# A change to a kernel

A Trainium2 kernel in raw Bass. Each change is traced through the code before it is run; then its result is given, and at the end why.

## The inputs

From the reference program:

~~~python
kernel_name = 'mk_gnn_resnorm_d4_gnn_r8_2a2450'
~~~

The reference program's inputs, by name, type and shape:

~~~text
x: float32 [3750, 128]
src: int32 [123750]
dst: int32 [123750]
edge_attr_10: float32 [123750, 10]
edge_attr_4: float32 [123750, 4]
edge_type_32: int32 [123750]
edge_weight: float32 [123750]
edge_weight1: float32 [123750, 1]
node_vec1: float32 [3750, 1]
L0_gnn_basis1: float32 [8, 128, 128]
L0_gnn_coeff1: float32 [32, 8]
L0_gnn_bias1: float32 [128]
L0_gnn_basis2: float32 [8, 128, 128]
L0_gnn_coeff2: float32 [32, 8]
L0_gnn_bias2: float32 [128]
L1_gnn_weight: float32 [128, 128]
L1_gnn_bias: float32 [128]
L2_gnn_W1: float32 [128, 128]
L2_gnn_as1: float32 [8, 16]
L2_gnn_ad1: float32 [8, 16]
L2_gnn_b1: float32 [128]
L2_gnn_W2: float32 [128, 128]
L2_gnn_as2: float32 [8, 16]
L2_gnn_ad2: float32 [8, 16]
L2_gnn_b2: float32 [128]
L3_gnn_W_sc0: float32 [32, 32]
L3_gnn_W_sc1: float32 [32, 32]
L3_gnn_W_l10: float32 [32, 32]
L3_gnn_W_l11: float32 [32, 32]
L3_gnn_W_l20: float32 [64, 32]
L3_gnn_W_l21: float32 [64, 32]
L3_gnn_W_fc1: float32 [10, 100]
L3_gnn_W_fc2: float32 [100, 128]
~~~

## The kernel

This version passes the check below. Parts that the changes do not touch are left out, as marked.

~~~python
from contextlib import ExitStack, contextmanager
import math
import concourse.bass as bass
from concourse import mybir
F32 = mybir.dt.float32
BF16 = mybir.dt.bfloat16
F16 = mybir.dt.float16
I32 = mybir.dt.int32
ALU = mybir.AluOpType
ACT = mybir.ActivationFunctionType
AX_X = mybir.AxisListType.X
DVE_ENGINE = mybir.EngineType.DVE
P = 128
N, E, D = 3750, 123750, 128
REL, BASES = 32, 8
HEADS, CH = 8, 16
# ... lines 17 to 37 left out
UNIT = 3
# ... lines 39 to 50 left out
BANKS = 6
# ... lines 52 to 82 left out
    def sb(name, shape, dt):
        return ctx.enter_context(nc.sbuf_tensor(f"{tag}_{name}", shape, dt))
# ... lines 85 to 93 left out
    env.ident = env.keep("ident", [P, P], F32)
    env.ident_bf = env.keep("ident_bf", [P, P], BF16)
    env.iota_bf = env.keep("iota_bf", [P, P], BF16)
    env.iota_row = env.keep("iota_row", [P, P], F32)
    env.above = env.keep("above", [P, P], F32)
    env.below = env.keep("below", [P, P], F32)
    env.ones = env.keep("ones", [P, P], F32)
    env.tile_mask = env.keep("tile_mask", [P, SLOT_BUFS], F32)
    env.head_mask = env.keep("head_mask", [P, HEADS], F32)
    env.head_sel = env.keep("head_sel", [P, HEADS], F32)
    env.head_sel_t = env.keep("head_sel_t", [HEADS, P], F32)
    env.head_rows = env.keep("head_rows", [P, P], F32)
    env.tile_sel = env.keep("tile_sel", [P, SLOT_BUFS], F32)
    env.other_tile = env.keep("other_tile", [P, SLOT_BUFS], F32)
    env.first_idx = env.keep("first_idx", [P, FIRSTS], I32)
    env.x = env.keep("x", [P, BLKS + 1, D], F32)
    env.stats = env.keep("stats", [P, BLKS, 6], F32)
    env.mean = env.keep("mean", [P, BLKS], F32)
    env.spread = env.keep("spread", [P, BLKS], F32)
    env.rstd = env.keep("rstd", [P, BLKS], F32)
    env.shift = env.keep("shift", [P, BLKS], F32)
    env.eps = env.keep("eps", [P, 1], F32)
# ... lines 116 to 119 left out
        sb, ps = stage_memory(nc, ctx, "setup")
# ... lines 121 to 186 left out
def sort_edges(env, inp, dst, records, relation_layers, weights_dram, table):
    nc = env.nc
    with ExitStack() as ctx:
        sb, ps = stage_memory(nc, ctx, "sort")
# ... lines 191 to 203 left out
        place_edges(env, records, lo_rows, weights_dram, table, parts)
def one_hots(dve, to, values, digits):
    wide = values.rearrange("p (q i) -> p q i", i=4).unsqueeze(2).to_broadcast(list(to.shape))
    return dve.tensor_tensor(to, wide, digits.unsqueeze(1).to_broadcast(list(to.shape)), ALU.is_equal)
def count_edges(env, inp, dst, records, layers, lo_rows, parts):
# ... lines 209 to 218 left out
    with ExitStack() as ctx:
        sb, ps = stage_memory(nc, ctx, "count")
        ints = {n: sb(f"{n}_i", [P, EC], I32) for n in ("src", "typ")}
        floats = {n: sb(f"{n}_in", [P, EC], F32) for n in ("w", "w1")}
# ... lines 223 to 252 left out
        def _(sp):
# ... lines 254 to 275 left out
            load_lanes(sp, floats["w1"], inp["edge_weight1"].rearrange("e o -> (e o)"), s["loaded"])
# ... lines 277 to 297 left out
        def _(dve):
# ... lines 299 to 301 left out
            for name in ("w", "w1"):
# ... lines 303 to 363 left out
        def _(act):
# ... lines 365 to 375 left out
            act.copy(recs[:, :, R_W1], floats["w1"][:, :])
# ... lines 377 to 397 left out
def place_edges(env, records, lo_rows, weights_dram, table, parts):
# ... lines 399 to 408 left out
    with ExitStack() as ctx:
        sb, ps = stage_memory(nc, ctx, "place")
# ... lines 411 to 440 left out
        table_rows = table.rearrange("(n h r) f -> n h (r f)", h=2, r=REL // 2)
# ... lines 442 to 485 left out
        def _(dve):
            def find_hots(b):
                j = b % 2
                now = slice(b * SB, (b + 1) * SB)
                wide = lo_wide[:, b % lo_bufs, :, :]
# ... lines 491 to 493 left out
                dve.tensor_tensor(hot_lo_t[:, j, :, :], wide, lane.unsqueeze(2).to_broadcast([P, SB, P]), ALU.is_equal)
                for k in range(SB):
                    op = dve.scalar_tensor_tensor(earlier[:, j, k, :], wide[:, k, :], lo_f32[:, b * SB + k:b * SB + k + 1], above,
# ... lines 497 to 646 left out
    env.rel_bias = keep("rel_bias", [P, 1])
    env.gcn_w = keep("gcn_w", [P, D])
    env.gcn_bias = keep("gcn_bias", [P, D])
    env.gat_w = [keep(f"gat_w{k}", [P, TABLE_WIDTH]) for k in range(2)]
    env.gat_bias1 = keep("gat_bias1", [P, 1])
    env.gat_bias2 = keep("gat_bias2", [P, D])
    env.attr = keep("attr", [P, BLKS])
    env.wy = keep("wy", [P, D])
    env.w_out = keep("w_out", [P, 4, D])
    env.fc1 = keep("fc1", [8 * LEN, 8, HID])
    env.w2 = keep("w2", [HID, D + 2 * MUL])
class ReloadAndPrepare(Beside):
    WEIGHTS_AT, X_AT, X_STEP = 140, 90, 4
    def __init__(self, env, inp, records, weights_dram, weights, acc):
        self.env, self.inp, self.records, self.weights_dram, self.weights, self.acc = env, inp, records, weights_dram, weights, acc
    def memory(self, sb, ps):
        env = self.env
# ... lines 664 to 679 left out
        env, inp, s = self.env, self.inp, self.s
# ... lines 681 to 720 left out
    def act(self, act):
        env, s = self.env, self.s
        def weigh(c):
            own = slice(c * PIECE, (c + 1) * PIECE)
            act.wait_ge(self.got[c % 3], 16 * (c // 3 + 1))
            act.copy(env.w1[:, own], self.rec[:, c % 3, :, R_W1])
# ... lines 727 to 754 left out
        env, s = self.env, self.s
# ... lines 756 to 782 left out
    def take(self, dve, c):
        env, s, rec = self.env, self.s, self.rec[:, c % 3, :, :]
        own = slice(c * PIECE, (c + 1) * PIECE)
        dve.wait_ge(self.got[c % 3], 16 * (c // 3 + 1))
        dve.tensor_copy(env.tab_idx[:, own], rec[:, :, R_TAB]).then_inc(s["indexed"], 1)
# ... lines 788 to 793 left out
    def clear(self, dve, acc):
        env, s = self.env, self.s
# ... lines 796 to 804 left out
        for t, fill in ((env.src_idx, 0), (env.tab_idx, 0), (env.dst_rel, 200.0), (env.w, 0.0), (env.w1, 0.0), (env.start, 0.0)):
# ... lines 806 to 808 left out
        env, s = self.env, self.s
# ... lines 810 to 833 left out
def second_table(env, weights, table, hidden, bias, hidden_rows, bases):
# ... lines 835 to 837 left out
    with ExitStack() as ctx:
        sb, ps = stage_memory(nc, ctx, "table2")
# ... lines 840 to 850 left out
        rows = table.rearrange("(n r) f -> n (r f)", r=REL)
# ... lines 852 to 930 left out
def gather_rows(pool, env, table, idx, bufs, landed, free, free_at, count=TILES):
    depth = bufs.shape[1]
    for t in range(count):
        if t >= depth:
            pool.wait_ge(free, free_at(t - depth + 1))
        pool.indirect_dma_start(bufs[:, t % depth, :], None, table,
# ... lines 937 to 950 left out
class ByBases(Beside):
# ... lines 952 to 955 left out
        self.env, self.basis_in, self.coeff_in = env, inp["L0_gnn_basis2"], inp["L0_gnn_coeff2"]
# ... lines 957 to 992 left out
    def clear(self, dve, acc):
        dve.memset(self.coeff[:, :], 0.0).then_inc(self.s["zeroed"], 1)
        dve.tensor_scalar(self.kind_i[:, :], self.env.tab_idx[:, self.FIRST:self.tiles[-1] + 1:self.STEP], REL - 1, None,
# ... lines 996 to 1008 left out
        return q if rest == 0 and 0 <= q < self.QUADS else None
    def pe_at(self, pe, t):
        s = self.s
        n, q = self.turned_at(t, self.TURN), self.quad_at(t, self.KIND)
        if n is not None:
            pe.wait_ge(s["kept"], self.turn_no["rows", n])
            pe.transpose(self.turn_ps[:, 0:P], self.stash(n), self.env.ident[:, :]).then_inc(s["turned"], 1)
        if q is not None:
            pe.wait_ge(s["kinds_made"], q + 1)
            pe.wait_ge(s["kept"], self.turn_no["kinds", q])
            pe.transpose(self.turn_ps[:, P:2 * P], self.kinds[:, :], self.env.ident[:, :]).then_inc(s["turned"], 1)
        q = self.quad_at(t, self.MIX)
        if q is not None:
            if q == 0:
                pe.wait_ge(s["loaded"], 16 * 5)
            pe.wait_ge(s["kept"], self.turn_no["mix", q])
            pe.matmul(self.turn_ps[:, 2 * P:2 * P + 4 * BASES], self.kinds_t[:, :], self.coeff[:, :], start=True,
                      stop=True).then_inc(s["turned"], 1)
        n = self.turned_at(t, self.MULTIPLY)
        if n is not None:
            pe.wait_ge(s["kept"], self.turn_no["rows", n] + 1)
            pe.wait_ge(s["weighed_dve"], n)
            pe.wait_ge(s["weighed_act"], n)
            for j in range(2):
                mm = pe.matmul(self.made_ps[j][:, :], self.rows_t[:, :], self.basis[:, 4 * j:4 * j + 4, :].rearrange("d b f -> d (b f)"),
                               start=True, stop=True)
            mm.then_inc(s["made"], 1)
    def dve_at(self, dve, t):
        s = self.s
        q, n = self.quad_at(t, self.KIND_MADE), self.turned_at(t, self.WEIGH)
        if q is not None:
            dve.tensor_tensor(self.kinds[:, :].rearrange("p (k r) -> p k r", r=REL), over_columns(self.kind[:, 4 * q:4 * q + 4], REL),
                              over_rows(self.env.iota_row[:, 0:REL], 4), ALU.is_equal).then_inc(s["kinds_made"], 1)
        if n is not None:
            dve.wait_ge(s["kept"], self.turn_no["mix", n // 4] + 1)
            dve.wait_ge(s["made"], n + 1)
            for b in range(2):
                dve.tensor_scalar(self.halves[:, b, :], self.made_by(b), self.share_of(n, b), None, ALU.mult)
            dve.drain()
            for b in range(2):
                last = dve.scalar_tensor_tensor(self.parts[:, b, :], self.made_by(2 + b), self.share_of(n, 2 + b), self.halves[:, b, :],
                                                ALU.mult, ALU.add)
            last.then_inc(s["weighed_dve"], 1)
    def act(self, act):
        s, multiplied = self.s, self.env.sig("sum_multiplied")
        for t in range(USED):
            n, q = self.turned_at(t, self.TURN), self.quad_at(t, self.KIND)
            if n is not None:
                act.wait_ge(s["turned"], self.turn_no["rows", n] + 1)
                act.copy(self.rows_t[:, :], self.turn_ps[:, 0:P]).then_inc(s["kept"], 1)
            if q is not None:
                act.wait_ge(s["turned"], self.turn_no["kinds", q] + 1)
                act.copy(self.kinds_t[:, :], self.turn_ps[:, P:2 * P]).then_inc(s["kept"], 1)
            q = self.quad_at(t, self.MIX)
            if q is not None:
                act.wait_ge(s["turned"], self.turn_no["mix", q] + 1)
                act.copy(self.share[:, q % 2, :], self.turn_ps[:, 2 * P:2 * P + 4 * BASES]).then_inc(s["kept"], 1)
            n = self.turned_at(t, self.MULTIPLY)
            if n is not None:
                act.wait_ge(s["kept"], self.turn_no["mix", n // 4] + 1)
                act.wait_ge(s["made"], n + 1)
                if n:
                    act.wait_ge(multiplied.sem, multiplied.at(self.tiles[n - 1] + 1))
                for b in range(4, BASES):
                    last = act.activation(self.parts[:, b - 2, :], self.made_by(b), ACT.Identity, scale=self.share_of(n, b))
                last.then_inc(s["weighed_act"], 1)
    def parts_of(self, pe, t):
        n = self.tiles.index(t)
        pe.wait_ge(self.s["weighed_dve"], n + 1)
        pe.wait_ge(self.s["weighed_act"], n + 1)
        return [self.parts[:, k, :] for k in range(self.PARTS)]
def sum_over_slots(env, tag, idx, table, weight, acc, degree=False, beside=None, banks=BANKS, stream=0, bases=None):
    nc = env.nc
    parts = 2 if degree else 1
    depth = 6
    beside = beside or Beside()
    with ExitStack() as ctx:
        sb, ps = stage_memory(nc, ctx, tag)
        rows = sb("rows", [P, depth, D], F32)
        hot = sb("hot", [P, HOTS, P], F32)
# ... lines 1089 to 1095 stand in the diff
        s = {n: v.sem for n, v in sig.items()}
        v = {n: v.at for n, v in sig.items()}
        beside.memory(sb, ps)
        digits = beside.digits(ps)
        early = bases.tiles if bases else ()
        def gathered(t):
            return len([u for u in range(t % depth, t + 1, depth) if u not in early])
        block = ctx.enter_context(nc.Block(no_gpsimd_drain=True))
        @block.sync
        def _(sp):
            beside.sync(sp)
        @block.gpsimd
        def _(pool):
            for t in range(USED):
                beside.pool_at(pool, t)
                if t in early:
                    continue
                if t >= depth:
                    pool.wait_ge(s["multiplied"], v["multiplied"](t - depth + 1))
                pool.indirect_dma_start(rows[:, t % depth, :], None, table, bass.IndirectOffsetOnAxis(ap=idx[:, t:t + 1], axis=0)
                                        ).then_inc(landed[t % depth].sem, 16)
        @block.scalar
        def _(act):
            beside.act(act)
        @block.vector
        def _(dve):
# ... lines 1122 to 1134 stand in the diff
            for t in range(USED):
                at = t + LEAD
                if t == 0 or at % SLOT_BUFS == 0:
                    starts = window_starts(env, at // SLOT_BUFS)
                if t + HOTS - 1 < USED:
                    build(t + HOTS - 1)
                dve.wait_ge(s["multiplied"], v["multiplied"](t + 1))
                dve.wait_ge(s["added"], v["added"](t + banks))
                window = acc[:, :, bass.ds(starts[at % SLOT_BUFS], P)]
                dve.tensor_tensor(window, window, sums[t % banks][:, 0:parts * P].rearrange("p (a n) -> p a n", a=parts),
                                  ALU.add).then_inc(s["added"], 1)
                beside.dve_at(dve, t)
        @block.tensor
        def _(pe):
            beside.pe_first(pe)
            for t in range(USED):
                beside.pe_at(pe, t)
                bank = sums[t % banks]
                if t in early:
                    tile_rows = bases.parts_of(pe, t)
                else:
                    pe.wait_ge(landed[t % depth].sem, landed[t % depth].at(16 * gathered(t)))
                    tile_rows = [rows[:, t % depth, :]]
                pe.wait_ge(s["hot_ready"], v["hot_ready"](t + 1))
                pe.wait_ge(s["added"], v["added"](t + 1))
                if degree:
                    pe.matmul(bank[0:1, P:2 * P], env.ones[:, 0:1], hot[:, t % HOTS, :], start=True, stop=True)
# ... lines 1162 to 1169 stand in the diff
            landed[k].passed(16 * len([t for t in range(k, USED, depth) if t not in early]))
def unit_blocks(u):
    return range(u * UNIT, (u + 1) * UNIT)
def find_spread(dve, env, own):
    (even_mean, even_m2), (odd_mean, odd_m2) = ((env.stats[:, own, k + 1], env.stats[:, own, k + 2]) for k in (0, 3))
    dve.tensor_tensor(env.spread[:, own], even_mean, odd_mean, ALU.subtract)
    dve.tensor_tensor(env.mean[:, own], even_mean, odd_mean, ALU.add)
    dve.tensor_tensor(env.rstd[:, own], even_m2, odd_m2, ALU.add)
    dve.drain()
    dve.scalar_tensor_tensor(env.spread[:, own], env.spread[:, own], 0.25, env.spread[:, own], ALU.mult, ALU.mult)
    dve.drain()
    return dve.scalar_tensor_tensor(env.rstd[:, own], env.rstd[:, own], 1.0 / D, env.spread[:, own], ALU.mult, ALU.add)
def find_shift(dve, env, own):
    dve.reciprocal(env.rstd[:, own], env.rstd[:, own])
    dve.drain()
    return dve.scalar_tensor_tensor(env.shift[:, own], env.mean[:, own], -0.5, env.rstd[:, own], ALU.mult, ALU.mult)
class Finish:
    updates = True
    def memory(self, sb, ps, spare):
        pass
    def pe_first(self, pe):
        pass
    def dve_first(self, dve):
        pass
    def act_first(self, act):
        pass
    def produce(self, pe, to, blk):
        pass
    def update(self, dve, u, made):
        pass
def finish_layer(env, tag, how, table, weights=None, width=None, scale=None):
    nc = env.nc
    with ExitStack() as ctx:
        sb, ps = stage_memory(nc, ctx, tag)
        made = [ps(f"made{j}", [P, 512], F32) for j in range(4)]
        turn = [ps(f"turn{j}", [P, 512], F32) for j in range(2)]
        out = [ps(f"out{j}", [P, 512], F32) for j in range(2)]
        x_t = sb("x_t", [P, 2, UNIT * P], F32)
        rows = sb("rows", [P, BLKS, width], F32) if weights is not None else None
        how.memory(sb, ps, out[1])
        s = {n: env.sig(f"{tag}_{n}").sem for n in (
            "made", "freed", "measured", "rooted", "shifted", "normed", "normed_last", "turned", "kept", "applied", "taken", "taken_dve", "stored")}
        block = ctx.enter_context(nc.Block(no_gpsimd_drain=True))
        freed = s["freed" if how.updates else "normed"]
        taken_by_dve = [u for u in range(UNITS) if u >= UNITS - 2 or (scale is not None and u % 2)]
        taken_by_act = [u for u in range(UNITS) if u not in taken_by_dve]
        def pair_blocks(g):
            return slice(2 * g * UNIT, 2 * (g + 1) * UNIT)
        def before_norm(u, k, b):
            return env.x[:, b, :] if how.updates else made[u % 4][:, k * P:(k + 1) * P]
        def out_rows(u):
            return rows[:, u * UNIT:(u + 1) * UNIT, :], out[u % 2][:, 0:UNIT * width].rearrange("p (b f) -> p b f", b=UNIT)
        def wait_taken(eng, u):
            if u in taken_by_dve:
                eng.wait_ge(s["taken_dve"], taken_by_dve.index(u) + 1)
            else:
                eng.wait_ge(s["taken"], taken_by_act.index(u) + 1)
        @block.tensor
        def _(pe):
            def make(u):
                if u >= 4:
                    pe.wait_ge(freed, u - 3)
                for k, b in enumerate(unit_blocks(u)):
                    mm = how.produce(pe, made[u % 4][:, k * P:(k + 1) * P], b)
                mm.then_inc(s["made"], 1)
            def turn_x(u):
                if u == UNITS - 1:
                    pe.wait_ge(s["normed_last"], 1)
                else:
                    pe.wait_ge(s["normed"], u + 1)
                for k, b in enumerate(unit_blocks(u)):
                    mm = pe.transpose(turn[u % 2][:, k * P:(k + 1) * P], env.x[:, b, :], env.ident[:, :])
                mm.then_inc(s["turned"], 1)
            def apply(u):
                pe.wait_ge(s["kept"], u + 1)
                if u >= 2:
                    wait_taken(pe, u - 2)
                for k in range(UNIT):
                    mm = pe.matmul(out[u % 2][:, k * width:(k + 1) * width], x_t[:, u % 2, k * P:(k + 1) * P],
                                   weights[:, 0:width], start=True, stop=True)
# ... lines 1250 to 1296 left out
                find_shift(dve, env, pair_blocks(g)).then_inc(s["shifted"], 1)
                if weights is not None and 2 * g - 3 in taken_by_dve:
                    take(2 * g - 3)
            u = UNITS - 1
            dve.wait_ge(s["shifted"], PAIRS)
            for k, b in enumerate(unit_blocks(u)):
                last = dve.tensor_scalar(env.x[:, b, :], before_norm(u, k, b), env.rstd[:, b:b + 1], env.shift[:, b:b + 1],
                                         ALU.mult, ALU.add)
            last.then_inc(s["normed_last"], 1)
            if weights is not None:
                for u in taken_by_dve:
                    if u > UNITS - 4:
                        take(u)
        @block.scalar
        def _(act):
            def norm(u):
                act.wait_ge(s["shifted"], u // 2 + 1)
                for k, b in enumerate(unit_blocks(u)):
                    last = act.activation(env.x[:, b, :], before_norm(u, k, b), ACT.Identity, bias=env.shift[:, b:b + 1],
                                          scale=env.rstd[:, b:b + 1])
                last.then_inc(s["normed"], 1)
            def keep(u):
                act.wait_ge(s["turned"], u + 1)
                if u >= 2:
                    act.wait_ge(s["applied"], u - 1)
                act.copy(x_t[:, u % 2, :], turn[u % 2][:, 0:UNIT * P]).then_inc(s["kept"], 1)
            def root(g):
                act.wait_ge(s["measured"], g + 1)
                own = pair_blocks(g)
                act.activation(env.rstd[:, own], env.rstd[:, own], ACT.Sqrt, bias=env.eps[:, 0:1]).then_inc(s["rooted"], 1)
            def take(u):
                act.wait_ge(s["applied"], u + 1)
                to, frm = out_rows(u)
                if scale is None:
                    act.copy(to, frm).then_inc(s["taken"], 1)
                    return
                for k, b in enumerate(unit_blocks(u)):
                    last = act.activation(to[:, k, :], frm[:, k, :], ACT.Identity, scale=scale[:, b:b + 1])
                last.then_inc(s["taken"], 1)
            how.act_first(act)
            root(0)
            for u in range(UNITS + 1):
                if u % 2 and u // 2 + 1 < PAIRS:
                    root(u // 2 + 1)
                if u < UNITS - 1:
                    norm(u)
                if weights is not None:
                    if u:
                        keep(u - 1)
                    if u >= 2 and u - 2 not in taken_by_dve:
                        take(u - 2)
        @block.sync
        def _(sp):
            count = 0
            for g in range(PAIRS):
                last = g == PAIRS - 1
                for part in ((2 * g,), (2 * g + 1,)) if last else ((2 * g, 2 * g + 1),):
                    own, u = slice(part[0] * UNIT, (part[-1] + 1) * UNIT), part[-1]
                    if weights is None:
                        if u == UNITS - 1:
                            sp.wait_ge(s["normed_last"], 1)
                        else:
                            sp.wait_ge(s["normed"], u + 1)
                        frm = env.x
                    else:
                        for v in part:
                            wait_taken(sp, v)
                        frm = rows
                    sp.dma_start(table.rearrange("(b p) f -> p b f", p=P)[:, own, :], frm[:, own, :]).then_inc(s["stored"], 16)
                    count += 1
            sp.wait_ge(s["stored"], 16 * count)
class RelationalEnd(Finish):
    updates = False
    def __init__(self, env, acc):
        self.env, self.acc = env, acc
    def produce(self, pe, to, blk):
        return pe.transpose(to, self.acc[:, 0, blk * P:(blk + 1) * P], self.env.ident[:, :])
def relational_layer(env, inp, records, weights_dram, table, x_table, hidden_rows, acc, flags):
    bases = ByBases(env, inp, acc, flags)
    with ExitStack() as ctx:
# ... lines 1377 to 1383 stand in the diff
class GraphSum(Beside):
    CROSSING_AT = 560
    def __init__(self, env, flags, acc):
        self.env, self.flags, self.acc = env, flags, acc
    def memory(self, sb, ps):
        self.wide = sb("flags_wide", [P, SLOT_BUFS, HEADS], F32)
        self.row_crossed = sb("row_crossed", [P, GRPS], F32)
        self.by_tile = sb("by_tile", [P, 1024], F32)
        self.turn_ps = ps("x_turn", [P, 512], F32)
        self.flag_ps = self.turn_ps
        self.s = {n: self.env.sig(f"graph_{n}").sem for n in ("x_turned", "x_kept", "wide", "turned", "kept", "by_tile", "folded", "crossed")}
    def quads(self):
        return range(-(-NPAD // 512))
    def pe_first(self, pe):
        for q in self.quads():
            if q:
                pe.wait_ge(self.s["x_kept"], q)
            for k, b in enumerate(range(4 * q, min(BLKS, 4 * q + 4))):
                mm = pe.transpose(self.turn_ps[:, k * P:(k + 1) * P], self.env.x[:, b, :], self.env.ident[:, :])
            mm.then_inc(self.s["x_turned"], 1)
    def act(self, act):
        for q in self.quads():
            cols = slice(q * 512, min(NPAD, q * 512 + 512))
            act.wait_ge(self.s["x_turned"], q + 1)
            act.copy(self.acc[:, 0, cols], self.turn_ps[:, 0:cols.stop - cols.start]).then_inc(self.s["x_kept"], 1)
        for g in range(GRPS):
            act.wait_ge(self.s["kept"], g + 1)
            act.copy(self.wide[:, :, :], over_columns(self.env.start[:, g * SLOT_BUFS:(g + 1) * SLOT_BUFS], HEADS)).then_inc(self.s["wide"], 1)
    def clear(self, dve, acc):
        flags, s = self.flags, self.s
        dve.memset(acc[:, 1, :], 0.0)
        dve.memset(acc[:, 0, NPAD:], 0.0)
        last = slice(GRPS * P, None)
        for name, fill in (("goes_on", 0.0), ("reset", -BIG), ("lead", 0.0)):
            dve.memset(flags[name][:, last], fill)
            firsts = flags[name][:, 0:GRPS * P].rearrange("p (g e) -> p g e", e=P)[:, :, 0:1]
            dve.memset(firsts, fill)
        dve.memset(flags["entered"][:, GRPS:], -BIG)
        dve.memset(flags["crossed"][:, :], -BIG)
        dve.memset(self.by_tile[:, TILES:], 0.0)
        dve.drain().then_inc(s["kept"], 1)
        dve.wait_ge(s["x_turned"], len(self.quads()))
        x = self.env.x[:, 0:BLKS, :]
        dve.tensor_tensor(x, x, over_rows(self.env.gcn_bias[:, :], BLKS), ALU.add)
        dve.wait_ge(s["x_kept"], len(self.quads()))
    def pe_at(self, pe, t):
        s = self.s
        g = t // 8
        if t % 8 == 4 and g < GRPS:
            pe.wait_ge(s["wide"], g + 1)
            if g == 0:
                pe.wait_ge(s["x_kept"], len(self.quads()))
            pe.transpose(self.flag_ps[:, 0:P], self.wide[:, :, :].rearrange("p c h -> p (c h)"), self.env.ident[:, :]).then_inc(s["turned"], 1)
        if t in (self.CROSSING_AT, self.CROSSING_AT + 8):
            half = (t - self.CROSSING_AT) // 8
            pe.wait_ge(s["by_tile"], 1)
            if half:
                pe.wait_ge(s["crossed"], 1)
            pe.matmul(self.turn_ps[0:HEADS, :], self.env.head_sel[:, :], self.by_tile[:, half * 512:half * 512 + 512],
                      start=True, stop=True).then_inc(s["folded"], 1)
    def dve_at(self, dve, t):
        flags, s = self.flags, self.s
        g = t // 8
        if t % 8 == 5 and g < GRPS:
            cols = slice(g * P + 1, (g + 1) * P)
            dve.wait_ge(s["turned"], g + 1)
            starts = self.flag_ps[:, 1:P]
            dve.tensor_scalar(flags["goes_on"][:, cols], starts, -1.0, 1.0, ALU.mult, ALU.add)
            dve.tensor_scalar(flags["reset"][:, cols], starts, -BIG, None, ALU.mult)
            dve.tensor_scalar(flags["entered"][:, g:g + 1], self.flag_ps[:, 0:1], -BIG, None, ALU.mult).then_inc(s["kept"], 1)
            dve.drain()
            dve.tensor_tensor_scan(flags["lead"][:, cols], flags["reset"][:, cols], flags["reset"][:, cols], 0.0, ALU.min, ALU.min)
        if t == self.CROSSING_AT - 8:
            ends = flags["lead"][:, 0:GRPS * P].rearrange("p (g e) -> p g e", e=P)[:, :, P - 1:P]
            dve.drain()
            dve.tensor_tensor(self.row_crossed[:, :].unsqueeze(2), ends, flags["entered"][:, 0:GRPS].unsqueeze(2), ALU.min)
            dve.drain()
            dve.tensor_tensor(self.by_tile[:, 0:TILES].rearrange("p (g k) -> p g k", k=SLOT_BUFS),
                              over_columns(self.row_crossed[:, :], SLOT_BUFS), over_rows(self.env.tile_mask[:, :], GRPS),
                              ALU.mult).then_inc(s["by_tile"], 1)
        if t in (self.CROSSING_AT + 4, self.CROSSING_AT + 12):
            half = (t - self.CROSSING_AT) // 8
            cols = slice(half * 512, min(TILES, half * 512 + 512))
            dve.wait_ge(s["folded"], half + 1)
            dve.tensor_copy(flags["crossed"][:, cols], self.turn_ps[0:HEADS, 0:cols.stop - cols.start]).then_inc(s["crossed"], 1)
class GraphEnd(Finish):
    def __init__(self, env, acc):
        self.env, self.acc = env, acc
    def memory(self, sb, ps, spare):
        self.deg_ps = spare
        self.dinv = sb("dinv", [P, BLKS], F32)
        self.turned, self.floored, self.rooted = (self.env.sig(f"gcn_{n}").sem for n in ("deg_turned", "deg_floored", "deg_rooted"))
    def pe_first(self, pe):
        for b in range(BLKS):
            mm = pe.transpose(self.deg_ps[:, b:b + 1], self.acc[0:1, 1, b * P:(b + 1) * P], self.env.ident[0:1, 0:1])
        mm.then_inc(self.turned, 1)
    def dve_first(self, dve):
        dve.wait_ge(self.turned, 1)
        dve.tensor_scalar(self.dinv[:, :], self.deg_ps[:, 0:BLKS], 1.0, None, ALU.max).then_inc(self.floored, 1)
        dve.wait_ge(self.rooted, 1)
        dve.reciprocal(self.dinv[:, :], self.dinv[:, :])
        dve.drain()
    def act_first(self, act):
        act.wait_ge(self.floored, 1)
        act.activation(self.dinv[:, :], self.dinv[:, :], ACT.Sqrt).then_inc(self.rooted, 1)
    def produce(self, pe, to, blk):
        return pe.matmul(to, self.acc[:, 0, blk * P:(blk + 1) * P], self.env.gcn_w[:, :], start=True, stop=True)
    def update(self, dve, u, made):
        for k, b in enumerate(unit_blocks(u)):
            x_blk = self.env.x[:, b, :]
            last = dve.scalar_tensor_tensor(x_blk, made[:, k * P:(k + 1) * P], self.dinv[:, b:b + 1], x_blk, ALU.mult, ALU.add)
# ... lines 1495 to 1501 stand in the diff
    width = D + 2 * HEADS
    with ExitStack() as ctx:
        sb, ps = stage_memory(nc, ctx, tag)
        rows = sb("rows", [P, PHASES * SLOT_BUFS, width], F32)
        scores = sb("scores", [P, PHASES, 2, SLOT_BUFS, HEADS], F32)
        score = sb("score", [P, P], F32)
        own_dst = sb("own_dst", [P, P], F32)
        neg_dst = sb("neg_dst", [P, P], F32)
        so_far = sb("so_far", [P, P], F32)
        next_reset = sb("next_reset", [P, P], BF16)
        largest = sb("largest", [P, P], F32)
        numer = sb("numer", [P, PHASES, P], F32)
        ends = sb("ends", [P, SLOT_BUFS], F32)
        chain = sb("chain", [HEADS, SLOT_BUFS + 1], F32)
        picked = sb("picked", [P, SLOT_BUFS], F32)
        came_in = sb("came_in", [P, 1], F32)
        first_max = sb("first_max", [P, 1], F32)
        drop = sb("drop", [P, SLOT_BUFS], F32)
        factor_row = sb("factor_row", [P, SLOT_BUFS], F32)
        p_col = sb("p_col", [P, P], F32)
        p_wide = sb("p_wide", [P, PHASES, SLOT_BUFS, D], F32)
        factor = sb("factor", [P, PHASES, SLOT_BUFS], F32)
        scaled = sb("scaled", [P, 4, HEADS, CH], F32)
        hot = sb("hot", [P, SLOT_BUFS, P], F32)
        dist = sb("dist", [P, 4, P], F32)
        turn_ps = ps("turn", [P, 2, 256], F32)
        p_ps = [ps(f"p{f}", [P, 512], F32) for f in range(PHASES)]
        small_ps = ps("small", [P, 512], F32)
        fold_ps, spread_ps, factor_ps = (small_ps[:, k * SLOT_BUFS:(k + 1) * SLOT_BUFS] for k in range(3))
        sums = [ps(f"sums{j}", [P, 2, 256], F32) for j in range(3)]
        landed = [env.sig(f"landed{k}") for k in range(PHASES * SLOT_BUFS)]
        names = ("arrived", "scores_staged", "turned", "kept", "ends_ready", "folded", "chained", "spread", "shifted",
                 "exped", "p_turned", "p_ready", "wide_ready", "dist_ready", "hot_ready", "scaled_ready", "multiplied", "added")
        sig = {n: env.sig(f"attend_{n}") for n in names}
        s = {n: x.sem for n, x in sig.items()}
        v = {n: x.at for n, x in sig.items()}
        held = PHASES * SLOT_BUFS
        first_rows = p_wide[:, 0, :, :].rearrange("p k d -> p (k d)")[:, 0:FIRSTS * width].rearrange("p (j f) -> p j f", j=FIRSTS)
        first_wide = p_wide[:, 1, 0:FIRSTS, :].rearrange("p j (k h) -> p j k h", h=HEADS)
        firsts_ps = small_ps[:, 256:256 + HEADS * FIRSTS]
        firsts = {n: env.sig(f"first_{n}") for n in ("gathered", "spread", "turned")}
        block = ctx.enter_context(nc.Block(no_gpsimd_drain=True))
        def tiles_of(g):
            return LAST_TILES if isinstance(g, int) and g == USED_GRPS - 1 else SLOT_BUFS
        def turns_of(g):
            return range(-(-tiles_of(g) // 4))
        @block.gpsimd
        def _(pool):
            for j in range(FIRSTS):
                pool.indirect_dma_start(first_rows[:, j, :], None, table,
                                        bass.IndirectOffsetOnAxis(ap=env.first_idx[:, j:j + 1], axis=0)
                                        ).then_inc(firsts["gathered"].sem, 16)
            gather_rows(pool, env, table, env.src_idx, rows, landed, s["multiplied"],
                        lambda n: v["multiplied"](held + n), count=USED)
        @block.sync
        def _(sp):
            with sp.Fori(0, WHOLE // PHASES) as i:
                for k in range(held):
                    sp.wait_ge(landed[k].sem, i * 16 + landed[k].at(16))
                    sp.sem_inc(s["arrived"], 1)
            for k in range(USED - WHOLE * SLOT_BUFS):
                sp.wait_ge(landed[k].sem, landed[k].at(16 * (WHOLE // PHASES + 1)))
                sp.sem_inc(s["arrived"], 1)
        @block.scalar
        def _(act):
            def take_scores(g, f, turn):
                four = slice(4 * turn, 4 * turn + 4)
                bufs = slice(f * SLOT_BUFS + 4 * turn, f * SLOT_BUFS + 4 * turn + 4)
                if turn == 0:
                    act.wait_ge(s["turned"], g + v["turned"](1))
                act.wait_ge(s["arrived"], g * SLOT_BUFS + v["arrived"](min(4 * turn + 4, tiles_of(g))))
                act.copy(scores[:, f, 0, four, :], rows[:, bufs, D:D + HEADS])
                act.copy(scores[:, f, 1, four, :], rows[:, bufs, D + HEADS:width]).then_inc(s["scores_staged"], 1)
            def stage_resets(g):
                act.copy(next_reset[:, :], flags["reset"][:, bass.ds(g * P + 1, P)])
            def exponentials(g, f):
                act.wait_ge(s["shifted"], g + v["shifted"](1))
                act.activation(numer[:, f, :], score[:, :], ACT.Exp)
                act.activation(factor_row[:, :], drop[:, :], ACT.Exp).then_inc(s["exped"], 1)
                if not isinstance(g, int) or g + 1 < USED_GRPS:
# ... lines 1582 to 1802 left out
def between_attentions(env, acc, table):
# ... lines 1804 to 1806 left out
    with ExitStack() as ctx:
        sb, ps = stage_memory(nc, ctx, "between")
        inverse = sb("inverse", [P, BLKS * HEADS], F32)
        wide = sb("wide", [P, 3, UNIT * HEADS, CH], F32)
# ... lines 1811 to 1821 left out
        def _(pe):
            def spread(u):
# ... lines 1824 to 1826 left out
                for k in range(UNIT):
                    pe_in = wide[:, u % 3, k * HEADS:(k + 1) * HEADS, :].rearrange("p h c -> p (h c)")
# ... lines 1829 to 1863 left out
        def _(act):
            def widen(u):
# ... lines 1866 to 1868 left out
                act.copy(wide[:, u % 3, :, :], over_columns(own, CH)).then_inc(s["widened"], 1)
# ... lines 1870 to 1880 left out
        def _(sp):
            for g in range(PAIRS):
                own = slice(2 * g * UNIT, 2 * (g + 1) * UNIT)
                sp.wait_ge(s["taken"], 2 * g + 2)
                sp.dma_start(table.rearrange("(b p) f -> p b f", p=P)[:, own, :], rows[:, own, :]).then_inc(s["stored"], 16)
# ... lines 1886 to 1888 left out
        self.env, self.acc = env, acc
# ... lines 1890 to 1910 left out
    def sb(name, shape, dt=F32):
        return ctx.enter_context(env.nc.sbuf_tensor(f"flags_{name}", shape, dt))
# ... lines 1913 to 1916 left out
def gat_layer(env, flags, acc, table):
    with ExitStack() as ctx:
        first_dst = ctx.enter_context(env.nc.sbuf_tensor("gat_first_dst", [P, HEADS * FIRSTS], F32))
        attend(env, "gat1sum", table, flags, first_dst, acc, added_to_x=env.gat_bias2[:, :])
        between_attentions(env, acc, table)
        attend(env, "gat2sum", table, flags, first_dst, acc)
def convolve(env, tag, table, records, fc1, w2, acc):
# ... lines 1924 to 1927 left out
    with ExitStack() as ctx:
        sb, ps = stage_memory(nc, ctx, tag)
# ... lines 1930 to 1968 left out
        def _(pool):
            gather_rows(pool, env, table, env.src_idx, rows, landed, s["multiplied"], lambda n: SLOT_BUFS + n, count=USED)
# ... lines 1971 to 2110 left out
        sb, ps = stage_memory(nc, ctx, "tpout")
# ... lines 2112 to 2200 left out
def tensor_layer(env, table, records, out):
    with ExitStack() as ctx:
        acc = ctx.enter_context(env.nc.sbuf_tensor("tp_acc", [P, 3, ACC], F32))
        convolve(env, "conv", table, records, env.fc1, env.w2, acc)
        finish_tensor_layer(env, acc, out)
def build(nc, inp, out):
    with ExitStack() as ctx:
# ... lines 2208 to 2210 left out
        env = Env(nc, ctx)
# ... lines 2212 to 2226 left out
        env.src_idx = env.keep("src_idx", [P, TILES + PHASES * SLOT_BUFS], I32)
        env.dst_rel = env.keep("dst_rel", [P, TILES + SLOT_BUFS], F32)
        env.win = env.keep("win", [1, LEAD + TILES], I32)
# ... lines 2230 to 2232 left out
        env.tab_idx = env.keep("tab_idx", [P, TILES + SLOT_BUFS], I32, till_summed)
        env.w = env.keep("w", [P, TILES + SLOT_BUFS], F32, till_summed)
        env.w1 = env.keep("w1", [P, TILES + SLOT_BUFS], F32, till_summed)
        env.start = env.keep("start", [P, TILES + SLOT_BUFS], F32, till_summed)
# ... lines 2237 to 2264 left out
~~~

## The check

Each version is built for the chip and then run in the instruction-level simulator with its race detector on. The run must end, and the outputs must be finite and agree with the reference within bounds. A version can fail by a data race, a semaphore race, a deadlock, NaN or inf, wrong values, a read of memory that it has not written, or a refusal by the build. The simulator fills memory that was never written with NaN and refuses most reads of bytes that still belong to an earlier tile.

## Change 1, to the kernel above

~~~diff
--- before.py
+++ after.py
@@ -1089,7 +1089,7 @@
         sums = [ps(f"sums{j}", [P, 512], F32) for j in range(banks)]
         if stream:
             streamed = ps("streamed", [P, 512], F32)
-            wide = sb("wide", [P, stream], BF16)
+            wide = sb("wide", [P, 4, P], BF16)
         landed = [env.sig(f"landed{k}") for k in range(depth)]
         names = ("hot_ready", "multiplied", "added")
         sig = {n: env.sig(f"sum_{n}") for n in names}
@@ -1122,13 +1122,13 @@
             def build(t):
                 dve.tensor_scalar(hot[:, t % HOTS, :], digits, env.dst_rel[:, t:t + 1], weight[:, t:t + 1],
                                   ALU.is_equal, ALU.mult).then_inc(s["hot_ready"], 1)
+            if stream:
+                dve.tensor_copy(wide[:, :, :], env.x[:, 0:4, :])
             dve.tensor_copy(digits, env.iota_row[:, :])
             beside.clear(dve, acc)
             if degree:
                 for bank in sums:
                     dve.memset(bank[:, P:2 * P], 0.0)
-            if stream:
-                dve.memset(wide[:, :], 0.0)
             dve.drain().then_inc(s["added"], banks)
             for t in range(HOTS - 1):
                 build(t)
@@ -1162,8 +1162,8 @@
                 for k, part in enumerate(tile_rows):
                     mm = pe.matmul(bank[:, 0:P], part, hot[:, t % HOTS, :], start=k == 0, stop=k == len(tile_rows) - 1)
                 mm.then_inc(s["multiplied"], 1)
-                if stream:
-                    pe.matmul(streamed[:, 0:stream], wide[:, 0:P], wide[:, :], start=True, stop=True)
+                for _ in range(stream):
+                    pe.matmul(streamed[:, :], wide[:, 0, :], wide[:, :, :].rearrange("p b f -> p (b f)"), start=True, stop=True)
         for n, count in (("hot_ready", USED), ("multiplied", USED), ("added", USED + banks)):
             sig[n].passed(count)
         for k in range(depth):
@@ -1377,7 +1377,7 @@
         weights = ctx.enter_context(env.nc.sbuf_tensor("rel_weights", [P, REL, D], F32))
         acc1 = ctx.enter_context(env.nc.sbuf_tensor("rel_acc", [P, 1, ACC], F32))
         prepare = ReloadAndPrepare(env, inp, records, weights_dram[REL:2 * REL, :], weights, acc)
-        sum_over_slots(env, "relsum1", env.tab_idx, table, env.w1, acc1, beside=prepare, banks=4)
+        sum_over_slots(env, "relsum1", env.tab_idx, table, env.w1, acc1, beside=prepare, banks=4, stream=2)
         second_table(env, weights, table, acc1[:, 0, :], inp["L0_gnn_bias1"], hidden_rows, bases)
     sum_over_slots(env, "relsum2", env.tab_idx, table, env.w1, acc[:, 0:1, :], beside=bases, banks=4, bases=bases)
     finish_layer(env, "relout", RelationalEnd(env, acc), x_table)
@@ -1495,7 +1495,7 @@
         return last
 def gcn_layer(env, x_in, flags, acc, table):
     sum_over_slots(env, "gcnsum", env.src_idx, x_in, env.w, acc, degree=True, beside=GraphSum(env, flags, acc),
-                   banks=5)
+                   banks=5, stream=2)
     finish_layer(env, "gcnout", GraphEnd(env, acc), table, env.gat_w[0], TABLE_WIDTH)
 def attend(env, tag, table, flags, first_dst, acc, added_to_x=None):
     nc = env.nc
~~~

### Trace

1. The diff, hunk by hunk.
   - Memory: `wide` goes from `[P, stream]` to `[P, 4, P]` BF16, which is 1024 bytes per partition. `streamed` stays one `[P, 512]` F32 PSUM tensor.
   - Vector prologue: a `tensor_copy` of `env.x[:, 0:4, :]` into `wide` is added first, and the zero memset of `wide` goes.
   - Tensor loop: `stream` matmuls per tile into `streamed`, with no increment.
   - `relsum1` and `gcnsum` each gain `stream=2`, so both allocate `wide` and `streamed`.

2. Shapes. `wide[:, 0, :]` is `[128, 128]` BF16. The moving view `p (b f)` is `[128, 512]` BF16, contiguous. The output is 512 fp32 values, or 2048 bytes, exactly one bank. The Trainium skill's PSUM page limits a matmul output to one bank, and this fits. Both operands are BF16 in SBUF and start at partition 0. The copy casts F32 to BF16 over equal shapes `[P, 4, P]` and `[P, 4, D]`, with D = 128. These closed forms are legal.

3. Is `wide` complete before TensorE reads it? The copy precedes `dve.drain().then_inc(s["added"], banks)`. At t=0 the tensor queue executes `pe.wait_ge(s["added"], v["added"](1))` before any matmul of that tile, and nothing raises `added` in this stage before the drain. At a middle t=100 and the last t=USED-1, `wide` has not been written again. The removed memset had no wait of its own. The write-to-read order closes on that drain and wait.

4. Do the additional matmuls upset counts? `mm.then_inc(s["multiplied"], 1)` stays on the useful matmul. At t=0 there is one `multiplied` increment, then two silent matmuls; at the last tile the same. `passed(USED)` and `USED + banks` still agree. `hot` and `rows` are released on `multiplied`, and the silent matmuls touch neither. `for _ in range(stream)` binds a local `_` in the tensor function and adds nothing when stream is 0.

5. Does `streamed` meet another accessor? Nothing reads it, and both silent matmuls use `start=True`. TensorE is its only engine, and the PSUM page says matmuls start and complete in program order. The first-matmul flag clears bits only in its own bank, so an open group in `sums` keeps its state. The last pair has no increment, so reuse in the next stage rests on the end of `nc.Block(no_gpsimd_drain=True)`, whose code is not printed. No printed line shows an unordered reuse.

6. PSUM room in `gcnsum`: five `sums`, one `streamed`, one `x_turn` and `digits` if it takes a bank give eight. `flag_ps` is an alias of `turn_ps`. That fits exactly. For `relsum1`: four `sums`, one `streamed`, `digits` at most one on the same assumption, and whatever `ReloadAndPrepare.memory` takes. Its allocations are left out, so two banks of headroom cannot be confirmed. The SBUF growth is 1 KiB, and the total cannot be formed.

7. `env.x` in `gcnsum`. Blocks 0 to 3 were written in `relout` by `norm`, from `act.activation(env.x[:, b, :], ...)`, in a prior block. The new copy is the first Vector instruction. `GraphSum.pe_first` also reads `env.x`, and two reads do not conflict. Later, `GraphSum.clear` writes `x + gcn_bias` in place. Could that overtake the copy's read? `dve.drain().then_inc(s["kept"], 1)` stands between them on the same queue, closing the write-after-read.

8. `env.x` in `relsum1`. This copy precedes every beside wait. Who wrote blocks 0 to 3? The tensor is kept from the environment, while setup and placement bodies are omitted. `ReloadAndPrepare` has `X_AT = 90` and receives `acc`. `RelationalEnd` has `updates = False` and transposes only `acc`, so the residual plausibly enters `acc` from `env.x` around tile 90. That suggests x is resident early, but a load inside this stage's `sync` would race or expose unwritten bytes. The deciding lines are left out; the printed lines show neither such a load nor the earlier writer.

9. Neighbours of the copy: `tensor_copy(digits, env.iota_row)` reads and writes different tensors. The values of `wide` reach only `streamed`, so no output depends on the BF16 rounding. The copy sits ahead of `beside.clear`, which waits in `gcnsum` for `x_turned`; PE produces that without needing `wide` or `added`, because `pe_first` runs before the loop. No cycle arises.

10. Weighing: counts, shapes, bank ownership and in-stage order hold. The riskiest new access is the early `env.x` read in `relsum1`, whose first writer is unseen; the `gcnsum` read closes by the `relout` writes and the drain in `clear`. Second is bank room in `relsum1`. No printed line establishes a failure, so a pass is forecast with those two reservations.

Verdict before the run: it passes the check (chance of passing: 69 in 100).

### Result

The version passed the check. It also gave the right result on a Trainium2 chip.

## Why change 1 passed

A near version failed with a data race:

~~~text
RaceCondition: Single-core race (core 0)
READ(x) without proper synchronization with prior op WRITE(x) which is DVE instruction #7344, but this READ is only synchronized with DVE instructions through #7343.
Prior Instruction I-62076 : DVE TensorTensor wait:S[graph_x_turned_3]>=8 out=[dt.float32@x_set:[[3968, 128], [1, 3840]]] in=[dt.float32@x_set:[[3968, 128], [1, 3840]], dt.float32@gcn_bias_set:[[128, 128], [0, 30], [1, 128]]] op=AluOpType.add 
Current Instruction I-62083 : DVE TensorCopy out=[dt.bfloat16@gcnsum_wide_set:[[512, 128], [1, 512]]] in=[dt.float32@x_set:[[3968, 128], [1, 512]]] 
~~~

From that version to this one:

~~~diff
--- before.py
+++ after.py
@@ -1123,4 +1123,6 @@
                 dve.tensor_scalar(hot[:, t % HOTS, :], digits, env.dst_rel[:, t:t + 1], weight[:, t:t + 1],
                                   ALU.is_equal, ALU.mult).then_inc(s["hot_ready"], 1)
+            if stream:
+                dve.tensor_copy(wide[:, :, :], env.x[:, 0:4, :])
             dve.tensor_copy(digits, env.iota_row[:, :])
             beside.clear(dve, acc)
@@ -1128,6 +1130,4 @@
                 for bank in sums:
                     dve.memset(bank[:, P:2 * P], 0.0)
-            if stream:
-                dve.tensor_copy(wide[:, :, :], env.x[:, 0:4, :])
             dve.drain().then_inc(s["added"], banks)
             for t in range(HOTS - 1):
~~~

The weak point is the Vector copy of `env.x[:, 0:4, :]` into `wide`. In `gcnsum`, `GraphSum.clear` rewrites the same tensor in place with `dve.tensor_tensor(x, x, ...gcn_bias..., ALU.add)`. Here the copy is issued before `beside.clear`, so it reads x as `relout` left it. The `dve.drain().then_inc(s["kept"], 1)` inside `clear` then stands between that read and the add.

The near version placed the copy after `clear`. After the add, `clear` only does `dve.wait_ge(s["x_kept"], ...)`, which the Scalar engine raises and which says nothing about the add. The bank memsets follow, and the first `dve.drain()` after the add comes after the copy. The message names exactly this pair: the TensorTensor add I-62076 is Vector #7344, while TensorCopy I-62083 is synchronized only through #7343.

The deciding rule is that program order on the Vector queue does not complete a write before a later read. The message enforces it, and the Trainium skill's VectorE page says the per-op DRAIN does not make a same-engine read-after-write safe. That page also measured that one intervening Vector op removes the stale read. Five memsets intervene in the near version, so harm there on a chip is not shown, and no chip run of it is given.

TensorE reads `wide` only after the drain that raises `added`.

The trace in hindsight. The forecast was right. Step 7 decided it: it names the in-place `x + gcn_bias` and closes the reordering on the `kept` drain. It treats only the write-after-read, and does not say that placement after `clear` would create an undrained read-after-write. Step 8 rested on left-out lines and a guess ("plausibly enters `acc` from `env.x`"), step 6 on unseen allocations in `ReloadAndPrepare.memory`, and step 5 on the unprinted end of the block. The pass settles, for the check, that blocks 0 to 3 of x are written and ordered before the `relsum1` copy, that both stages fit their banks, and that reuse of `streamed` is accepted.

To carry over: when a Vector read is added beside a helper that updates the same tensor in place, check for a drain or a semaphore of that update between write and read; a wait on another engine's semaphore that does not follow from the update does not cover it, while a read placed before the helper's own drain, where that drain stands ahead of the update, needs only its earlier writer to be ordered.
